# A change to a kernel

A Trainium2 kernel in Tile for eight cores. Each change is traced through the code before it is run; then its result is given, and at the end why.

## The inputs

From the reference program:

~~~python
kernel_name = 'mk_seq_preln_d1_jaxref_r4_6215c9'
~~~

The reference program's inputs, by name, type and shape, before any split over the cores:

~~~text
L0_attn_x: bfloat16 [8, 1024, 256]
L0_attn_in_proj_w: bfloat16 [1024, 256]
L0_attn_conv_w: bfloat16 [512, 512, 4]
L0_attn_conv_b: bfloat16 [512]
L0_attn_dt_w: bfloat16 [512, 512]
L0_attn_dt_b: bfloat16 [512]
L0_attn_A_log: bfloat16 [512, 16]
L0_attn_D: bfloat16 [512]
L0_attn_B_w: bfloat16 [16, 512]
L0_attn_C_w: bfloat16 [16, 512]
L0_attn_out_w: bfloat16 [256, 512]
L0_ffn_gate_w: bfloat16 [8, 256]
L0_ffn_w_gate: bfloat16 [8, 256, 352]
L0_ffn_w_up: bfloat16 [8, 256, 352]
L0_ffn_w_down: bfloat16 [8, 352, 256]
L0_ffn_sw_gate: bfloat16 [256, 352]
L0_ffn_sw_up: bfloat16 [256, 352]
L0_ffn_sw_down: bfloat16 [352, 256]
L0_ffn_shared_gate_w: bfloat16 [1, 256]
~~~

## The kernel

This version passes the check below.

~~~python
from contextlib import ExitStack, nullcontext
from concourse import mybir
from concourse.masks import make_identity
OP = mybir.AluOpType
ACT = mybir.ActivationFunctionType
BF = mybir.dt.bfloat16
F32 = mybir.dt.float32
C8 = ("core_a", "core_b", "hbm")
GROUPS = [list(range(8))]
T, DM, DI, NS = 1024, 256, 512, 16
SIZES = (384, 384, 256)
STARTS = (0, 384, 768)
NCH = len(SIZES)
LM = max(SIZES)
E, I = 8, 352
ITS = [(0, 128), (128, 128), (256, 96)]
EPS_A, EPS_B = 1.078125, 9.275972843170166e-07
EXPM5 = 0.006737946999085467
def input_shard_spec():
    return {"L0_attn_x": (C8, None, None)}
def kernel(tc, ins, outs):
    nc = tc.nc
    V, S, G, PE, SP = nc.vector, nc.scalar, nc.gpsimd, nc.tensor, nc.sync
    g = {k.split("_", 1)[1]: v for k, v in ins.items()}
    x_d = g["attn_x"]
    with ExitStack() as st:
        const = st.enter_context(tc.sbuf_pool(name="const", bufs=1))
        chk = st.enter_context(tc.sbuf_pool(name="chk", bufs=2))
        ring = st.enter_context(tc.sbuf_pool(name="ring", bufs=4))
        wk = st.enter_context(tc.sbuf_pool(name="wk", bufs=2))
        sm = st.enter_context(tc.sbuf_pool(name="sm", bufs=2))
        ident = const.tile([128, 128], BF, name="ident")
        make_identity(nc, ident[:])
        load_cm = tc.sbuf_pool(name="load", bufs=1)
        load = load_cm.__enter__()
        ps0_cm = tc.psum_pool(name="ps0", bufs=8)
        ps0 = ps0_cm.__enter__()
        def pst(shape, dt=F32):
            return ps0.tile(list(shape), dt, name="ps0_t", tag="ps0_t")
        cw = []
        for a in range(4):
            t = load.tile([128, DI * 4], BF, name=f"cw{a}")
            cw.append(t)
        xs = const.tile([128, 8, DM], BF, name="xs")
        def ld_cw(a):
            SP.dma_start(out=cw[a][:], in_=g["attn_conv_w"][a * 128:(a + 1) * 128, :, :].rearrange("o i k -> o (i k)"))
        ld_cw(0)
        SP.dma_start(out=xs[:], in_=x_d[0, :, :].rearrange("(a p) c -> p a c", p=128))
        for a in range(1, 4):
            ld_cw(a)
        ipx = load.tile([128, 4, DM], BF, name="ipx")
        SP.dma_start(out=ipx[:], in_=g["attn_in_proj_w"][0:DI, :].rearrange("(a p) c -> p a c", p=128))
        bcw = load.tile([32, DI], BF, name="bcw")
        SP.dma_start(out=bcw[0:16, :], in_=g["attn_B_w"][:, :])
        SP.dma_start(out=bcw[16:32, :], in_=g["attn_C_w"][:, :])
        dtw = load.tile([128, 4, DI], BF, name="dtw")
        SP.dma_start(out=dtw[:], in_=g["attn_dt_w"][:, :].rearrange("(a p) i -> p a i", p=128))
        alog = load.tile([128, 4, NS], BF, name="alog")
        S.dma_start(out=alog[:], in_=g["attn_A_log"][:, :].rearrange("(a p) n -> p a n", p=128))
        small = load.tile([128, 3, 4], BF, name="small")
        with nc.allow_non_contiguous_dma("per-channel vectors"):
            for k, nm in enumerate(("attn_conv_b", "attn_dt_b", "attn_D")):
                S.dma_start(out=small[:, k, :], in_=g[nm][:].rearrange("(a p) -> p a", p=128))
        ipz = load.tile([128, 4, DM], BF, name="ipz")
        SP.dma_start(out=ipz[:], in_=g["attn_in_proj_w"][DI:2 * DI, :].rearrange("(a p) c -> p a c", p=128))
        ow = load.tile([128, 2, DI], BF, name="ow")
        SP.dma_start(out=ow[:], in_=g["attn_out_w"][:, :].rearrange("(a p) i -> p a i", p=128))
        gw = load.tile([9, DM], BF, name="gw")
        SP.dma_start(out=gw[0:8, :], in_=g["ffn_gate_w"][:, :])
        SP.dma_start(out=gw[8:9, :], in_=g["ffn_shared_gate_w"][:, :])
        mhalf = const.tile([128, 8], F32, name="mhalf")
        V.memset(mhalf[:], -0.5)
        zer = const.tile([1, 512], BF, name="zer")
        V.memset(zer[:], 0.0)
        NBM = LM // 64
        duT = [const.tile([65, NBM, 4, 128], BF, name=f"duT{i}") for i in range(2)]
        Bd = [const.tile([65, NBM, NS, 64], BF, name=f"Bd{i}") for i in range(2)]
        eps = const.tile([1, 2, 512], BF, name="eps")
        V.memset(eps[:, 0, :], EPS_A)
        V.memset(eps[:, 1, :], EPS_B)
        for i in range(2):
            S.dma_start(out=duT[i][64:65, :, :, :].rearrange("p a b c -> p (a b c)").rearrange("p (x y) -> p x y", y=512),
                        in_=eps[:, 0, :].unsqueeze(1).to_broadcast([1, NBM, 512]))
            S.dma_start(out=Bd[i][64:65, :, :, :].rearrange("p a b c -> p (a b c)").rearrange("p (x y) -> p x y", y=512),
                        in_=eps[:, 1, :].unsqueeze(1).to_broadcast([1, 2 * NBM, 512]))
        xnT = const.tile([128, 2, 3 + T], BF, name="xnT")
        V.memset(xnT[:, :, 0:3], 0.0)
        hl = const.tile([128, 4, NS], BF, name="hl")
        zs = const.tile([128, 4, T], BF, name="zs")
        last_act = [None]
        def act(*args, **kw):
            with tc.issue_after(last_act[0]) if last_act[0] is not None else nullcontext():
                i = S.activation(*args, **kw)
            last_act[0] = i.ins if hasattr(i, "ins") else i
        def ln_stats(mv, src):
            stt = sm.tile([128, 6], F32, name="stt")
            V.bn_stats(stt[:], src)
            V.bn_aggr(mv, stt[:])
        def ln_rstd(mv, n):
            rs = sm.tile([128, n], F32, name="rs", padded_shape=[128, 4])
            ve = sm.tile([128, n], F32, name="ve", padded_shape=[128, 4])
            V.tensor_scalar(ve[:], mv[:, 0:n, 1], 1e-5, None, OP.add)
            G.tensor_tensor(rs[:], ve[:], mhalf[:, 0:n], OP.pow)
            return rs
        def ln1(lo, hi, pst):
            mv = sm.tile([128, 4, 2], F32, name="mv")
            for tt in range(lo, hi):
                ln_stats(mv[:, tt - lo, :], xs[:, tt, :])
            rs = ln_rstd(mv, hi - lo)
            for tt in range(lo, hi):
                xn = wk.tile([128, DM], BF, name="xn")
                V.tensor_scalar(xn[:], xs[:, tt, :], mv[:, tt - lo, 0:1], rs[:, tt - lo:tt - lo + 1], OP.subtract, OP.mult)
                pt = pst((128, 2, 128), BF)
                for cc_ in range(2):
                    PE.transpose(pt[:, cc_, :], xn[:, cc_ * 128:(cc_ + 1) * 128], ident[:])
                a = tt * 128 + 3
                S.copy(xnT[:, :, a:a + 128], pt[:])
        cwT = load.tile([128, 4, 4, DI], BF, name="cwT")
        wcv = const.tile([128, 8, DI], BF, name="wcv")
        ln1(0, 3, pst)
        for k in range(4):
            for ib in range(4):
                p0 = pst((128, DI), BF)
                for a in range(4):
                    PE.transpose(p0[:, a * 128:(a + 1) * 128],
                                 cw[a][:].rearrange("o (i k) -> o i k", k=4)[:, ib * 128:(ib + 1) * 128, k], ident[:])
                if (k * 4 + ib) % 2:
                    V.tensor_copy(cwT[:, k, ib, :], p0[:])
                else:
                    S.copy(cwT[:, k, ib, :], p0[:])
        for k in range(4):
            for c in range(2):
                p1 = pst((128, DI))
                for ib in range(4):
                    PE.matmul(p1[:], lhsT=ipx[:, ib, c * 128:(c + 1) * 128], rhs=cwT[:, k, ib, :], start=(ib == 0), stop=(ib == 3))
                if c:
                    V.tensor_copy(wcv[:, c * 4 + k, :], p1[:])
                else:
                    S.copy(wcv[:, c * 4 + k, :], p1[:])
        bcT = const.tile([128, 4, 32], BF, name="bcT")
        p5 = pst((128, 4, 32), BF)
        for ib in range(4):
            PE.transpose(p5[:, ib, :], bcw[:, ib * 128:(ib + 1) * 128], ident[0:32, 0:32])
        V.tensor_copy(bcT[:], p5[:])
        dtT = const.tile([128, 4, DI], BF, name="dtT")
        for ib in range(4):
            p2 = pst((128, DI), BF)
            for a in range(4):
                PE.transpose(p2[:, a * 128:(a + 1) * 128], dtw[:, a, ib * 128:(ib + 1) * 128], ident[:])
            V.tensor_copy(dtT[:, ib, :], p2[:])
        smf = const.tile([128, 3, 4], F32, name="smf")
        V.tensor_copy(smf[:], small[:])
        hdtb = const.tile([128, 4], F32, name="hdtb")
        V.tensor_scalar(hdtb[:], smf[:, 1, :], 0.5, None, OP.mult)
        An = const.tile([128, 4, NS], F32, name="An")
        act(An[:], alog[:], ACT.Exp)
        V.tensor_scalar(An[:], An[:], -1.0, None, OP.mult)
        dD = const.tile([128, 4, 128], BF, name="dD")
        for a in range(4):
            V.tensor_scalar(dD[:, a, :], ident[:], smf[:, 2, a:a + 1], None, OP.mult)
        zT = const.tile([128, 2, DI], BF, name="zT")
        owT = const.tile([128, 4, DM], BF, name="owT")
        gT = const.tile([128, 2, 9], BF, name="gT")
        def late_consts():
            for c in range(2):
                p4 = ps((128, 4, 128), BF)
                for a in range(4):
                    PE.transpose(p4[:, a, :], ipz[:, a, c * 128:(c + 1) * 128], ident[:])
                S.copy(zT[:, c, :], p4[:].rearrange("p a b -> p (a b)"))
            for ib in range(4):
                p4 = ps((128, 2, 128), BF)
                for a in range(2):
                    PE.transpose(p4[:, a, :], ow[:, a, ib * 128:(ib + 1) * 128], ident[:])
                S.copy(owT[:, ib, :], p4[:].rearrange("p a b -> p (a b)"))
            p6 = ps((128, 2, 16), BF)
            for c in range(2):
                PE.transpose(p6[:, c, 0:9], gw[:, c * 128:(c + 1) * 128], ident[0:9, 0:9])
            S.copy(gT[:], p6[:, :, 0:9])
        ps0_cm.__exit__(None, None, None)
        psw = st.enter_context(tc.psum_pool(name="psw", bufs=3, reuse_waits="tile"))
        psb = st.enter_context(tc.psum_pool(name="psb", bufs=2, reuse_waits="tile"))
        psy = st.enter_context(tc.psum_pool(name="psy", bufs=1, reuse_waits="tile"))
        pso = st.enter_context(tc.psum_pool(name="pso", bufs=1, reuse_waits="tile"))
        c_d = nc.dram_tensor("c_scr", [NCH, 16, LM], BF)
        w_d = nc.dram_tensor("w_scr", [NCH, 9, LM], BF)
        def ps(shape, dt=F32):
            return psw.tile(list(shape), dt, name="psw_t", tag="psw_t")
        chunks = [dict() for _ in range(NCH)]
        def phase_a(c):
            d = chunks[c]
            t0, L = STARTS[c], SIZES[c]
            NB = L // 64
            u = chk.tile([128, 4, L], BF, name="u", padded_shape=[128, 4, LM])
            for o in range(4):
                pu = ps((128, L))
                n = 0
                for k in range(4):
                    for cc_ in range(2):
                        PE.matmul(pu[:], lhsT=wcv[:, cc_ * 4 + k, o * 128:(o + 1) * 128], rhs=xnT[:, cc_, t0 + k:t0 + k + L],
                                  start=(n == 0), stop=(n == 7))
                        n += 1
                S.activation(u[:, o, :], pu[:], ACT.Identity, bias=smf[:, 0, o:o + 1])
                yield
            pb = ps((16, L))
            for k in range(4):
                PE.matmul(pb[:], lhsT=bcT[:, k, 16:32], rhs=u[:, k, :], start=(k == 0), stop=(k == 3))
            bcs = wk.tile([16, L], BF, name="bcs", padded_shape=[16, LM])
            S.copy(bcs[:], pb[:])
            SP.dma_start(out=c_d[c, :, 0:L], in_=bcs[:])
            Cb = []
            for q in range(4):
                b = chk.tile([128, 4, L], BF, name=f"cb{q}", padded_shape=[128, 4, LM])
                SP.dma_start(out=b[:], in_=c_d[c, q * 4:q * 4 + 4, 0:L].unsqueeze(0).to_broadcast([128, 4, L]))
                Cb.append(b)
            pbt = ps((64, NB, NS))
            for tb in range(NB):
                for k in range(4):
                    PE.matmul(pbt[:, tb, :], lhsT=u[:, k, tb * 64:(tb + 1) * 64], rhs=bcT[:, k, 0:16], start=(k == 0), stop=(k == 3))
            btk = wk.tile([64, NB, NS], BF, name="btk", padded_shape=[64, NBM, NS])
            V.tensor_copy(btk[:], pbt[:])
            bd = Bd[c % 2]
            yield
            dt = chk.tile([128, 4, L], F32, name="dt", padded_shape=[128, 4, LM])
            dT = duT[c % 2]
            yg = chk.tile([128, 4, L], BF, name="yg", bufs=1, padded_shape=[128, 4, LM])
            d.update(u=u, Cb=Cb, dt=dt, bd=bd, dT=dT, yg=yg)
            def mk_bd(q, eng):
                eng.tensor_tensor(bd[0:64, 0:NB, q * 4:q * 4 + 4, :],
                                  btk[:, :, q * 4:q * 4 + 4].unsqueeze(3).to_broadcast([64, NB, 4, 64]),
                                  ident[0:64, 0:64].unsqueeze(1).unsqueeze(1).to_broadcast([64, NB, 4, 64]), OP.mult)
            for o in range(4):
                pd = ps((128, L))
                for k in range(4):
                    PE.matmul(pd[:], lhsT=dtT[:, k, o * 128:(o + 1) * 128], rhs=u[:, k, :], start=(k == 0), stop=(k == 3))
                th = wk.tile([128, L], F32, name="th", padded_shape=[128, LM])
                S.activation(th[:], pd[:], ACT.Tanh, bias=hdtb[:, o:o + 1], scale=0.5)
                V.tensor_scalar(th[:], th[:], 0.5, 0.5, OP.mult, OP.add)
                V.tensor_scalar(dt[:, o, :], th[:], 1e-4, 1.0, OP.max, OP.min)
                du = wk.tile([128, L], BF, name="du", padded_shape=[128, LM])
                V.tensor_tensor(du[:], dt[:, o, :], u[:, o, :], OP.mult)
                pd = ps((64, NB, 128), BF)
                for tb in range(NB):
                    PE.transpose(pd[:, tb, :], du[:, tb * 64:(tb + 1) * 64], ident[:])
                S.copy(dT[0:64, 0:NB, o, :], pd[:])
                mk_bd(o, V if c == 0 and o < 2 else G)
                yield
        def zgate(lo, hi):
            for o in range(4):
                pz = ps((128, hi - lo))
                for cc_ in range(2):
                    PE.matmul(pz[:], lhsT=zT[:, cc_, o * 128:(o + 1) * 128], rhs=xnT[:, cc_, 3 + lo:3 + hi],
                              start=(cc_ == 0), stop=(cc_ == 1))
                act(zs[:, o, lo:hi], pz[:], ACT.Silu)
        a_t, py_t = {}, {}
        def exps(k):
            c, m = divmod(k, 8)
            if c >= NCH:
                return
            o, q = divmod(m, 2)
            L = SIZES[c]
            a = ring.tile([128, 8, L], BF, name="a", bufs=3, padded_shape=[128, 8, LM])
            for j in range(8):
                act(a[:, j, :], chunks[c]["dt"][:, o, :], ACT.Exp, scale=An[:, o, q * 8 + j:q * 8 + j + 1])
            V.tensor_scalar(a[:], a[:], EXPM5, None, OP.max)
            a_t[k] = a
        def scan_group(c, o, q):
            d = chunks[c]
            L = SIZES[c]
            NB = L // 64
            if q == 0:
                py_t[0] = psy.tile([128, L], F32, name="py", padded_shape=[128, 512])
                PE.matmul(py_t[0][:], lhsT=dD[:, o, :], rhs=d["u"][:, o, :], start=True, stop=False)
            py = py_t[0]
            h = ring.tile([128, 4, L], BF, name="h", bufs=4, padded_shape=[128, 4, LM])
            a = a_t[c * 8 + o * 2 + q // 2]
            for j in range(4):
                n = q * 4 + j
                pb = psb.tile([128, L], F32, name="pb", padded_shape=[128, 512])
                for tb in range(NB):
                    PE.matmul(pb[:, tb * 64:(tb + 1) * 64], lhsT=d["dT"][:, tb, o, :], rhs=d["bd"][:, tb, n, :],
                              start=True, stop=True)
                V.tensor_tensor_scan(h[:, j, :], a[:, n % 8, :], pb[:],
                                     0.0 if c == 0 else hl[:, o, n:n + 1], op0=OP.mult, op1=OP.add)
            if c < NCH - 1:
                V.tensor_copy(hl[:, o, q * 4:q * 4 + 4], h[:, :, L - 1])
            G.tensor_tensor(h[:], h[:], d["Cb"][q][:], OP.mult)
            for j in range(4):
                PE.matmul(py[:], lhsT=ident[:], rhs=h[:, j, :], start=False, stop=(q == 3 and j == 3))
            if q == 3:
                V.tensor_tensor(d["yg"][:, o, :], py[:], zs[:, o, STARTS[c]:STARTS[c] + L], OP.mult)
        def scan(c, extra, nx):
            done = 0
            for k in range(16):
                if k % 2 == 0:
                    exps(c * 8 + k // 2 + 2)
                scan_group(c, k // 4, k % 4)
                want = (k + 1) * nx // 16 if c else (k + 1) * nx // 11
                while done < want:
                    next(extra, None)
                    done += 1
            for _ in extra:
                pass
        def moe(c):
            d = chunks[c]
            L = SIZES[c]
            TT, T0 = L // 128, STARTS[c] // 128
            last = c == NCH - 1
            x1 = bc.tile([128, TT, DM], F32, name="x1", padded_shape=[128, LM // 128, DM])
            x2T = bc.tile([128, 2, L], BF, name="x2T", padded_shape=[128, 2, LM])
            wT = bc.tile([9, L], BF, name="wT", padded_shape=[9, LM])
            mv = sm.tile([128, 4, 2], F32, name="mv")
            for tt in range(TT):
                po = ps((128, DM))
                for k in range(4):
                    PE.matmul(po[:], lhsT=d["yg"][:, k, tt * 128:(tt + 1) * 128], rhs=owT[:, k, :],
                              start=(k == 0), stop=(k == 3))
                V.tensor_tensor(x1[:, tt, :], po[:], xs[:, T0 + tt, :], OP.add)
                ln_stats(mv[:, tt, :], x1[:, tt, :])
                yield
            rs = ln_rstd(mv, TT)
            for tt in range(TT):
                x2 = wk.tile([128, DM], BF, name="x2")
                V.tensor_scalar(x2[:], x1[:, tt, :], mv[:, tt, 0:1], rs[:, tt:tt + 1], OP.subtract, OP.mult)
                pt = ps((128, 2, 128), BF)
                for cc_ in range(2):
                    PE.transpose(pt[:, cc_, :], x2[:, cc_ * 128:(cc_ + 1) * 128], ident[:])
                S.copy(x2T[:, :, tt * 128:(tt + 1) * 128], pt[:])
                yield
            pl = ps((128, TT, 9))
            for tt in range(TT):
                for cc_ in range(2):
                    PE.matmul(pl[:, tt, :], lhsT=x2T[:, cc_, tt * 128:(tt + 1) * 128], rhs=gT[:, cc_, :],
                              start=(cc_ == 0), stop=(cc_ == 1))
            lg = sm.tile([128, TT, 9], F32, name="lg", padded_shape=[128, 4, 9])
            V.tensor_copy(lg[:], pl[:])
            m8 = sm.tile([128, TT, 8], F32, name="m8", padded_shape=[128, 4, 8])
            for tt in range(TT):
                V.max(m8[:, tt, :], lg[:, tt, 0:8])
            lm = sm.tile([128, TT, 8], F32, name="lm", padded_shape=[128, 4, 8])
            V.tensor_tensor(lm[:], lg[:, :, 0:8], m8[:, :, 0:1].to_broadcast([128, TT, 8]), OP.subtract)
            act(lm[:], lm[:], ACT.Exp)
            we = sm.tile([128, TT, 8], F32, name="we", padded_shape=[128, 4, 8])
            V.tensor_tensor(we[:], lg[:, :, 0:8], m8[:, :, 1:2].to_broadcast([128, TT, 8]), OP.is_ge)
            V.tensor_tensor(we[:], we[:], lm[:], OP.mult)
            su = sm.tile([128, TT], F32, name="su", padded_shape=[128, 4])
            V.tensor_reduce(su[:], we[:], mybir.AxisListType.X, OP.add)
            V.reciprocal(su[:], su[:])
            w9 = sm.tile([128, TT, 9], BF, name="w9", padded_shape=[128, 4, 9])
            V.tensor_tensor(w9[:, :, 0:8], we[:], su[:].unsqueeze(2).to_broadcast([128, TT, 8]), OP.mult)
            sg = sm.tile([128, TT], F32, name="sg", padded_shape=[128, 4])
            S.activation(sg[:], lg[:, :, 8], ACT.Tanh, scale=0.5)
            V.tensor_scalar(w9[:, :, 8], sg[:], 0.5, 0.5, OP.mult, OP.add)
            pw = ps((9, TT, 128), BF)
            for tt in range(TT):
                PE.transpose(pw[:, tt, :], w9[:, tt, :], ident[:])
            S.copy(wT[:], pw[:].rearrange("p a b -> p (a b)"))
            SP.dma_start(out=w_d[c, :, 0:L], in_=wT[:])
            wb = bc.tile([128, 9, L], BF, name="wb", padded_shape=[128, 9, LM])
            SP.dma_start(out=wb[:], in_=w_d[c, :, 0:L].unsqueeze(0).to_broadcast([128, 9, L]))
            pos = pso.tile([128, 4, DM], F32, name="pos")
            for i in range((TT + 1) // 2):
                PE.matmul(pos[:, 2 * i:2 * i + 2, :], lhsT=zer[:, 0:128], rhs=zer[:].rearrange("p (a b) -> p a b", a=2),
                          start=True, stop=False, skip_group_check=True)
            yield
            for e0 in range(0, 9, 3):
                sl, wts = {}, {}
                for e in range(e0, e0 + 3):
                    wg = bc.tile([128, 2, I], BF, name="wg", bufs=3)
                    wu = bc.tile([128, 2, I], BF, name="wu", bufs=4)
                    wd = bc.tile([128, 3, DM], BF, name="wd", bufs=4)
                    sg_, su_, sd_ = ((g["ffn_w_gate"][e, :, :], g["ffn_w_up"][e, :, :], g["ffn_w_down"][e, :, :]) if e < 8 else
                                     (g["ffn_sw_gate"][:, :], g["ffn_sw_up"][:, :], g["ffn_sw_down"][:, :]))
                    SP.dma_start(out=wg[:], in_=sg_.rearrange("(c p) i -> p c i", p=128))
                    SP.dma_start(out=wu[:], in_=su_.rearrange("(c p) i -> p c i", p=128))
                    SP.dma_start(out=wd[:, 0:2, :], in_=sd_[0:256, :].rearrange("(k p) h -> p k h", p=128))
                    SP.dma_start(out=wd[0:96, 2, :], in_=sd_[256:352, :])
                    wts[e] = (wu, wd)
                    for it, (o, sz) in enumerate(ITS):
                        pg = ps((128, L))
                        for cc_ in range(2):
                            PE.matmul(pg[0:sz, :], lhsT=wg[:, cc_, o:o + sz], rhs=x2T[:, cc_, :], start=(cc_ == 0), stop=(cc_ == 1))
                        sl[e, it] = bc.tile([128, L], BF, name="sl", bufs=10, padded_shape=[128, LM])
                        act(sl[e, it][0:sz, :], pg[0:sz, :], ACT.Silu)
                yield
                for e in range(e0, e0 + 3):
                    wu, wd = wts[e]
                    xe = bc.tile([128, 2, L], BF, name="xe", bufs=2, padded_shape=[128, 2, LM])
                    V.tensor_tensor(xe[:], x2T[:], wb[:, e, :].unsqueeze(1).to_broadcast([128, 2, L]), OP.mult)
                    for it, (o, sz) in enumerate(ITS):
                        pu = ps((128, L))
                        for cc_ in range(2):
                            PE.matmul(pu[0:sz, :], lhsT=wu[:, cc_, o:o + sz], rhs=xe[:, cc_, :], start=(cc_ == 0), stop=(cc_ == 1))
                        av = bc.tile([128, L], BF, name="av", bufs=2, padded_shape=[128, LM])
                        V.tensor_tensor(av[0:sz, :], sl[e, it][0:sz, :], pu[0:sz, :], OP.mult)
                        for tt in range(TT):
                            PE.matmul(pos[:, tt, :], lhsT=av[0:sz, tt * 128:(tt + 1) * 128], rhs=wd[0:sz, it, :],
                                      start=False, stop=(e == 8 and it == 2), skip_group_check=True)
                        yield
            fin = bc.tile([128, TT, DM], BF, name="fin", padded_shape=[128, LM // 128, DM])
            d["fin"] = fin
            for tt in range(TT):
                V.tensor_tensor(fin[:, tt, :], pos[:, tt, :], x1[:, tt, :], OP.add)
        def send(c):
            TT = SIZES[c] // 128
            for i0 in range(0, TT, 2):
                ix = range(i0, min(TT, i0 + 2))
                got = [bc.tile([128, 8, DM], BF, name="got", bufs=2) for _ in ix]
                with tc.collective(replica_groups=GROUPS, shared_outs=[t_[:] for t_ in got], sems=len(got)) as cc:
                    ks = [cc.remote_dma_broadcast_einops(t_[:], chunks[c]["fin"][:, i, :], remote_sem=sem, repeat="R p f -> S p R f")
                          for t_, i, sem in zip(got, ix, cc.sems)]
                    for t_, k, sem in zip(got, ks, cc.sems):
                        cc.wait_inc(sem, k, acquire=[t_[:]])
                for t_, i in zip(got, ix):
                    t0 = STARTS[c] + i * 128
                    SP.dma_start(out=outs[0][:, t0:t0 + 128, :].rearrange("r p f -> p r f"), in_=t_[:])
        def seq(*gens):
            for x in gens:
                yield from x
        def zstep(lo, hi):
            zgate(lo, (lo + hi) // 2)
            zgate((lo + hi) // 2, hi)
            yield
        for _ in phase_a(0):
            pass
        exps(0)
        exps(1)
        late_consts()
        ln1(3, 6, ps)
        ln1(6, 8, ps)
        load_cm.__exit__(None, None, None)
        bc = st.enter_context(tc.sbuf_pool(name="bc", bufs=1, reuse_waits="tile"))
        zgate(0, SIZES[0])
        scan(0, seq(phase_a(1), zstep(384, 1024)), 11)
        scan(1, seq(phase_a(2), moe(0)), 47)
        send(0)
        scan(2, moe(1), 37)
        send(1)
        for _ in moe(2):
            pass
        send(2)
~~~

## The check

Each version is built for the chip and then run in the instruction-level simulator with its race detector on. The run must end, and the outputs must be finite and agree with the reference within bounds. A version can fail by a data race, a semaphore race, a deadlock, NaN or inf, wrong values, a read of memory that it has not written, or a refusal by the build. The simulator fills memory that was never written with NaN and refuses most reads of bytes that still belong to an earlier tile. Tile gives a tile its slot at its first write; tiles of one tag take their slots in the order in which the code first writes them, while other ready work may be reordered; a deadlock over slots is found when the kernel is built.

## Change 1, to the kernel above

~~~diff
--- before.py
+++ after.py
@@ -70,12 +70,12 @@
         SP.dma_start(out=gw[8:9, :], in_=g["ffn_shared_gate_w"][:, :])
         mhalf = const.tile([128, 8], F32, name="mhalf")
         V.memset(mhalf[:], -0.5)
-        zer = const.tile([1, 512], BF, name="zer")
+        zer = const.tile([1, 128], BF, name="zer")
         V.memset(zer[:], 0.0)
         NBM = LM // 64
         duT = [const.tile([65, NBM, 4, 128], BF, name=f"duT{i}") for i in range(2)]
         Bd = [const.tile([65, NBM, NS, 64], BF, name=f"Bd{i}") for i in range(2)]
-        eps = const.tile([1, 2, 512], BF, name="eps")
+        eps = load.tile([1, 2, 512], BF, name="eps")
         V.memset(eps[:, 0, :], EPS_A)
         V.memset(eps[:, 1, :], EPS_B)
         for i in range(2):
@@ -263,29 +263,39 @@
                 act(a[:, j, :], chunks[c]["dt"][:, o, :], ACT.Exp, scale=An[:, o, q * 8 + j:q * 8 + j + 1])
             V.tensor_scalar(a[:], a[:], EXPM5, None, OP.max)
             a_t[k] = a
+        def raw(i):
+            return i.ins if hasattr(i, "ins") else i
+        h_t, last_b = {}, [None]
         def scan_group(c, o, q):
             d = chunks[c]
             L = SIZES[c]
             NB = L // 64
-            if q == 0:
-                py_t[0] = psy.tile([128, L], F32, name="py", padded_shape=[128, 512])
-                PE.matmul(py_t[0][:], lhsT=dD[:, o, :], rhs=d["u"][:, o, :], start=True, stop=False)
-            py = py_t[0]
-            h = ring.tile([128, 4, L], BF, name="h", bufs=4, padded_shape=[128, 4, LM])
+            h = ring.tile([128, 4, L], BF, name="h", bufs=5, padded_shape=[128, 4, LM])
             a = a_t[c * 8 + o * 2 + q // 2]
             for j in range(4):
                 n = q * 4 + j
-                pb = psb.tile([128, L], F32, name="pb", padded_shape=[128, 512])
-                for tb in range(NB):
-                    PE.matmul(pb[:, tb * 64:(tb + 1) * 64], lhsT=d["dT"][:, tb, o, :], rhs=d["bd"][:, tb, n, :],
-                              start=True, stop=True)
+                with tc.high_priority(offset=400):
+                    pb = psb.tile([128, L], F32, name="pb", padded_shape=[128, 512])
+                    for tb in range(NB):
+                        last_b[0] = raw(PE.matmul(pb[:, tb * 64:(tb + 1) * 64], lhsT=d["dT"][:, tb, o, :], rhs=d["bd"][:, tb, n, :],
+                                                  start=True, stop=True))
                 V.tensor_tensor_scan(h[:, j, :], a[:, n % 8, :], pb[:],
                                      0.0 if c == 0 else hl[:, o, n:n + 1], op0=OP.mult, op1=OP.add)
             if c < NCH - 1:
                 V.tensor_copy(hl[:, o, q * 4:q * 4 + 4], h[:, :, L - 1])
             G.tensor_tensor(h[:], h[:], d["Cb"][q][:], OP.mult)
-            for j in range(4):
-                PE.matmul(py[:], lhsT=ident[:], rhs=h[:, j, :], start=False, stop=(q == 3 and j == 3))
+            h_t[c, o, q] = h
+        def y_group(c, o, q):
+            d = chunks[c]
+            L = SIZES[c]
+            h = h_t.pop((c, o, q))
+            with tc.issue_after(last_b[0]):
+                if q == 0:
+                    py_t[0] = psy.tile([128, L], F32, name="py", padded_shape=[128, 512])
+                    PE.matmul(py_t[0][:], lhsT=dD[:, o, :], rhs=d["u"][:, o, :], start=True, stop=False)
+                py = py_t[0]
+                for j in range(4):
+                    PE.matmul(py[:], lhsT=ident[:], rhs=h[:, j, :], start=False, stop=(q == 3 and j == 3))
             if q == 3:
                 V.tensor_tensor(d["yg"][:, o, :], py[:], zs[:, o, STARTS[c]:STARTS[c] + L], OP.mult)
         def scan(c, extra, nx):
@@ -294,6 +304,12 @@
                 if k % 2 == 0:
                     exps(c * 8 + k // 2 + 2)
                 scan_group(c, k // 4, k % 4)
+                g_ = c * 16 + k - 2
+                if g_ >= 0:
+                    y_group(g_ // 16, g_ % 16 // 4, g_ % 4)
+                if c == NCH - 1 and k == 15:
+                    y_group(c, 3, 2)
+                    y_group(c, 3, 3)
                 want = (k + 1) * nx // 16 if c else (k + 1) * nx // 11
                 while done < want:
                     next(extra, None)
@@ -359,7 +375,7 @@
             SP.dma_start(out=wb[:], in_=w_d[c, :, 0:L].unsqueeze(0).to_broadcast([128, 9, L]))
             pos = pso.tile([128, 4, DM], F32, name="pos")
             for i in range((TT + 1) // 2):
-                PE.matmul(pos[:, 2 * i:2 * i + 2, :], lhsT=zer[:, 0:128], rhs=zer[:].rearrange("p (a b) -> p a b", a=2),
+                PE.matmul(pos[:, 2 * i:2 * i + 2, :], lhsT=zer[:], rhs=wcv[0:1, 0, :].rearrange("p (a b) -> p a b", a=2),
                           start=True, stop=False, skip_group_check=True)
             yield
             for e0 in range(0, 9, 3):
~~~

### Trace

1. Hunks in order.
   - `zer` shrinks from [1, 512] to [1, 128].
   - `eps` moves from pool `const` to pool `load`.
   - `scan_group` loses the `py` allocation and its matmuls. `h` goes from 4 to 5 buffers, the `pb` matmuls enter `tc.high_priority(offset=400)`, and `last_b[0]` records the last of them.
   - A new `y_group` holds the `py` tile (pool `psy`, one slot), the dD matmul, the four identity matmuls and the write of `yg`, under `tc.issue_after(last_b[0])`.
   - `scan` calls `y_group` two groups late, across chunk boundaries, and flushes two groups at the end of the last chunk.
   - The zeroing matmul of `pos` takes `zer[:]` and `wcv[0:1, 0, :]`.

2. `zer` and `pos`. lhsT is [1, 128] of zeros and rhs is [1, 512] bf16 seen as [1, 2, 256]; the output is 512 fp32, one bank of 2 KiB. Who writes `wcv[0:1, 0, :]`? `S.copy(wcv[:, c * 4 + k, :], p1[:])` with c=0, k=0 does, long before `moe`. Its values are finite, so zero times them is zero. The only other user of `zer` was the old rhs. This closes.

3. `eps` in `load`. It is written by two `V.memset` calls and read by the four broadcast DMAs, all emitted before `load_cm.__exit__`. The pool is open when the tile is made. `bc` reuses that space, and the four DMAs are recorded readers that the release of `eps` waits for. Nothing reads `eps` later.

4. Space. `h` adds 4·384·2 = 3072 bytes per partition, while `const` loses 768 for `zer` and 2048 for `eps`. The net growth outside `load` is about 256 bytes, so the sum is skipped.

5. Can the five `h` slots lock up? Group g writes `h` number g, which needs number g-5 released. `y_group(g-5)` is ordered behind `last_b` of group g-3, and those `pb` matmuls wait only on scans of group g-3 and earlier. Those scans need `h` slots freed by group g-8. The chain always points backwards, so no cycle arises here.

6. `py` and its reads. With one slot, `py` for o+1 is first written in `y_group(c, o+1, 0)`, after the `yg` write of o is emitted in `y_group(c, o, 3)`. One accumulation group is open at a time: the dD matmul has start=True and the last identity matmul has stop=True. `d["u"]` for chunk 0 is last read by `y_group(0,3,0)` at scan(0), k=14. `u` of chunk 2 takes that slot only from `phase_a(2)`, during scan(1). This holds.

7. `yg` has `bufs=1`, and its producer now runs late. In scan(1) the last two groups of chunk 0 come out at k=0 (g_=14, group (0,3,2)) and k=1 (g_=15, group (0,3,3)). So `yg(0)[:, 3, :]` is written at k=1 of scan(1). When does `moe(0)` read it? `extra` there is `seq(phase_a(2), moe(0))`, and `phase_a` has 4+1+4 = 9 yields. With nx=47, want is 2, 5, 8, 11 for k=0..3. The tenth `next`, at k=3, is the first to enter `moe(0)`. The write is emitted two trips before the read, so chunk 0 is in order.

8. The slot handover from `yg(0)` to `yg(1)`: the first write of `yg(1)` is in `y_group(1,0,3)`, where g_=19, so k=5. `moe(0)` reads for tt=0 and 1 at k=3 and tt=2 at k=4, all emitted earlier. No cycle.

9. The same question for chunk 1: is `yg(1)[:, 3, :]` written before `moe(1)` reads it? In scan(1), k=15 gives g_=29, group (1,3,1). The flush `if c == NCH - 1 and k == 15` is false for c=1. So groups (1,3,2) and (1,3,3) are left for scan(2).
   - scan(2), k=0: `scan_group(2,0,0)`, then g_=30, which is `y_group(1,3,2)`; q=2, so no `yg` write.
   - Still k=0: `want = 1 * 37 // 16 = 2`, and `extra` is `moe(1)` itself, with no `phase_a` before it. Two `next` calls run tt=0 and tt=1.
   - Each runs `PE.matmul(po[:], lhsT=d["yg"][:, k, tt * 128:(tt + 1) * 128], ...)` for k=0..3, with k=3 included.
   - scan(2), k=1: g_=31, `y_group(1,3,3)`, and only now `V.tensor_tensor(d["yg"][:, o, :], ...)` with o=3.

10. Does anything make the earlier reads wait for that write? Dependencies are recorded from the access history as instructions are traced; a write traced after a read becomes a write that waits for the reader. So the matmuls for tt=0 and 1 with k=3 are ordered before the write of o=3. `yg(1)` already has its slot from o=0, and columns 0..255 of its o=3 part have not been written under that tile. With one slot, those bytes were last written as `yg(0)`. The read touches bytes still belonging to an earlier tile, on any schedule. Only tt=2, at k=1, follows the write.

11. Remaining places. Chunk 2 is flushed at k=15 with (2,3,2) and (2,3,3) before `moe(2)` runs, so its `yg` is whole. The `hl` copy stays in `scan_group`, ahead of the in-place multiply on `h` as before. `h_t` keys are popped once each. `issue_after` adds order only on the PE queue, and the scans that feed `y_group` are two groups older.

12. Weighing. Steps 2 to 8 and 11 close. Step 9 finds reads of `yg(1)[:, 3, 0:256]` emitted ahead of their only writer, certain on every schedule, because the fixed arithmetic of nx=37 starts `moe(1)` on the first trip. The forecast is a refused read of bytes that belong to the earlier `yg` tile.

Verdict before the run: it reads memory that it has not written, or goes out of bounds (chance of passing: 4 in 100).

### Result

The version read memory that it had not written, or went out of bounds.

~~~text
concourse.bass_interp.WorkerFailure: Worker process crashed during simulation: 1 (exit code 1), 2 (exit code 1), 3 (exit code 1), 4 (exit code 1), 5 (exit code 1), 6 (exit code 1), 7 (exit code 1), 8 (exit code 1)
Worker 1 raised RuntimeError: Attempt to read data for sbuf tensor yg_1044 (id: 102) accessed memory that's potentially conflicting with
- yg_492 (line 225, id: 58)
(The other workers' errors are in this exception's `raised`, and on stderr.)
~~~

## Trying a fix

Steps 9 and 10 found this fault: `yg_1044` is the `yg` of chunk 1, `yg_492` that of chunk 0, sharing the slot of `bufs=1`. The repair keeps the two-group lag and holds `moe(1)` back for the two `next` calls of the first trip.

~~~diff
--- before.py
+++ after.py
@@ -450,5 +450,5 @@
         scan(1, seq(phase_a(2), moe(0)), 47)
         send(0)
-        scan(2, moe(1), 37)
+        scan(2, seq(range(2), moe(1)), 39)
         send(1)
         for _ in moe(2):
~~~

With nx=39, `want` is 2 at k=0, spent on `range(2)`, and 4 at k=1, after `y_group(1,3,3)` has written the last part of `yg`. The third read block comes at k=2, before `yg(2)` is first written at k=5. No space changes, and the 37 yields of `moe(1)` still fit. The remaining risk is a slot deadlock or a race that the crash hid; the backward order of `h`, `py` and `yg` speaks against both. Chance of passing: 88 in 100.

The patched version passed the check.

The pass confirms that starting `moe(1)` two `next` calls later cures the fault; the patched version was not run on a chip. The two-group lag stays. The first two steps of `moe(1)` are now emitted at k=1 instead of k=0. That `yg_1044` is the tile of chunk 1 is inferred from the order of events, since the message names no chunk. The `eps`, `zer` and `h` hunks passed only together.

## Why change 1 failed

The rule that decides the case is in the check's text and the message: the simulator refuses most reads of bytes that still belong to an earlier tile, and this matmul's read is one of them. In the passing kernel `scan_group` did the `py` matmuls and the `yg` write itself, so chunk 1 was complete when `scan(1)` ended. A chip would be harmed: Tile orders the later write behind the reads, so stale chunk 0 values enter the result (not run).

The trace in hindsight. The forecast was right, for the right cause, and steps 9 and 10 decided it. The run of the patched version bears them out: with `moe(1)` entered at k=1, after the last `yg` write of chunk 1, the check passes.

Recounted: nine yields in `phase_a`; the tenth `next` at k=3; `moe(0)` reads at k=3 and k=4 ahead of k=5; the 256-byte growth in step 4. These counts hold.

Three side remarks are wrong, and the verdict rests on none of them. Step 1 puts the write of `yg` under `tc.issue_after(last_b[0])`, but the last `if q == 3:` stands outside that block. Step 5 says the `pb` matmuls wait only on scans; they also wait for `dT` and `bd`, which `phase_a` wrote earlier. Step 11 calls the scans that feed `y_group` two groups older; in the flush at k=15 of the last chunk they are one group older for (2,3,2) and of the same group for (2,3,3).

The failing run was built, so the `h` chain held no slot deadlock; it does not test the outputs with the `zer` operand and the `eps` move. The patched version leaves those lines as they are, and its pass shows that the check accepts them together. No second fault showed.

To carry over. When a producer is delayed by some groups across a chunk boundary and flushed only at the end, write out the last groups of each chunk and compare their trip with the first trip on which the consumer generator reads what those groups write. Do it for every chunk, since a leading generator such as `phase_a(2)` hides the gap in one chunk and not in the next.
